# A change to a kernel

A Trainium2 kernel in raw Bass for eight cores. Each change is traced through the code before it is run; then its result is given, and at the end why.

## The inputs

The reference program's inputs, by name, type and shape, before any split over the cores:

~~~text
L0_attn_x: float32 [16, 512, 128]
L0_attn_ig_w: float32 [8, 16, 16]
L0_attn_ig_b: float32 [8, 16]
L0_attn_ag_w: float32 [8, 16, 16]
L0_attn_ag_b: float32 [8, 16]
L0_attn_a_param: float32 [128]
L0_ffn_wqkv: float32 [2, 128, 1536]
L0_ffn_q_scale: float32 [2, 64]
L0_ffn_k_scale: float32 [2, 64]
L0_ffn_wo: float32 [2, 512, 128]
L0_ffn_ln_g: float32 [2, 128]
L0_ffn_ln_b: float32 [2, 128]
L0_ffn_w1: float32 [2, 128, 682]
L0_ffn_b1: float32 [2, 682]
L0_ffn_w2: float32 [2, 341, 128]
L0_ffn_b2: float32 [2, 128]
~~~

## The kernel

This version passes the check below. Parts that the changes do not touch are left out, as marked.

~~~python
from contextlib import ExitStack
from itertools import count
import numpy as np
import concourse.bass as bass
from concourse import mybir
F32 = mybir.dt.float32
BF16 = mybir.dt.bfloat16
F32R = mybir.dt.float32r
ALU = mybir.AluOpType
ACT = mybir.ActivationFunctionType
AX = mybir.AxisListType
P = 128
CORES = 8
ALL_SEQS, TOKENS, DIM = 16, 512, 128
SEQS = ALL_SEQS // CORES
TPS = TOKENS // P
HEADS, DH, WINDOW = 8, 64, 64
INNER = HEADS * DH
# ... lines 19 to 24 left out
WIDE = SEQS * P
# ... lines 26 to 28 left out
SHIFT = dict(enumerate((-8.227, -3.286, -3.28, 0.671, 0.674), start=-1))
def start(n):
    return n + SHIFT[n // PASS]
UNIT, PAIR, BETWEEN, NORMS, ONCE = range(5)
PE_AT = {
    UNIT: dict(qk=(-0.274, -0.244), values=(-0.012, 0.656), turn_q=(0.857, 0.963), turn_k=(0.987, 0.97),
               scores=(1.513, 1.032), probs_0=(2.031, 1.77), probs_1=(2.297, 1.851), times_v0=(2.388, 2.002),
               times_v1=(2.636, 2.383), turn_o=(3.434, 2.595)),
    PAIR: dict(out_proj=3.683, mid=3.782, norm_T=4.411, hidden=4.713, down=4.974),
    BETWEEN: dict(x_T=5.76, gates=6.316, back=8.419),
    NORMS: dict(y0_T=9.682),
    ONCE: dict(bias_of_w1=2.693)}
ACT_AT = {
    UNIT: dict(squares=(-1.278, -1.247), values=(-1.006, -0.415), norms=(-0.577, -0.722), copy_q=(-0.017, -0.116),
               copy_k=(0.01, -0.086), exps_0=(1.11, 0.77), exps_1=(1.17, 0.907), copy_out=(2.188, 1.407)),
    PAIR: dict(hi=-2.692, mid_norm=3.169, copy_norm=3.261, gelu=3.594),
    BETWEEN: dict(copy_x=4.813, gate_tanh=5.581, decays=6.055, multiplier=6.58, prefixes=6.733),
    NORMS: dict(copy_y0=8.8),
# ... lines 47 to 65 stand in the diff
    PAIR: dict(store=17.01),
    BETWEEN: dict(),
    NORMS: dict(),
    ONCE: dict()}
BANK = dict(qk=(0, 6), values=5, turn_q=3, turn_k=7, scores=(7, 1), probs_0=4, probs_1=5, times_v=(4, 5), turn_o=3,
            out_proj=2, mid=2, norm_T=2, hidden=(2, 3, 7), down=1, x_T=4, gates=0, back=3, y0_T=1, bias_of_w1=2)
LOG_EXP, GELU_TANH, SQRT = "natural_log_exp_and_others", "gelu_and_others", "sqrt_and_others"
QK_SCALE = 8.0
EPS = 1e-5
MASKED = 1e25
HIGHEST = 3.0e38
C_IDENT, C_MASK, C_ROPE = 0, P, 3 * P
C_ALL = C_ROPE + 2 * TPS * 2 * DH
S_LNG, S_LNB, S_B1 = 0, LAYERS, 2 * LAYERS
S_GB = S_B1 + LAYERS * 2 * NCH
# ... lines 81 to 83 left out
def shape_constants():
# ... lines 85 to 99 left out
    scale = base[None, :] ** ((pos - TOKENS // 2) / float(WINDOW // 2))[:, None]
    cos, sin = np.cos(ang), np.sin(ang)
    rope = np.zeros((TOKENS, 2, 2, DH))
    for n, s in enumerate((-scale * QK_SCALE, 1.0 / scale)):
# ... lines 104 to 108 left out
class Unit:
    def __init__(self, n):
        self.n, self.par = n, n % 2
# ... lines 112 to 114 left out
class Pair:
    def __init__(self, m):
        self.m, self.n, self.par = m, SEQS * m, m % 2
# ... lines 118 to 123 left out
        self.begun = (self.call + 1) * TPS + self.tile
        self.ended = self.call * TPS + self.tile
        self.next = m + 1 if self.tile < TPS - 1 else m
def kinds_of(p):
    kinds = [PAIR] if p.m >= 0 else []
    if p.last and p.call < CALLS - 1:
        kinds += [BETWEEN, NORMS] if p.call >= 0 else [NORMS]
    return kinds + [ONCE] * (p.m == 0)
def in_order(when):
# ... lines 133 to 137 left out
    for u in map(Unit, range(UNITS)):
        for stage, after in when[UNIT].items():
            steps.append((start(u.n) + (after[u.par] if isinstance(after, tuple) else after), u.n, stage, u))
    return [(stage, u) for _, _, stage, u in sorted(steps, key=lambda step: step[:3])]
def due(value):
    return max(value, 0)
def build(nc, x_in, wqkv_in, wo_in, w1_in, w2_in, gate_in, small_in, consts, out):
    with ExitStack() as ctx:
        def sb(name, shape, dt=F32):
            return ctx.enter_context(nc.sbuf_tensor(name, shape, dt))
        def sem(name):
            return ctx.enter_context(nc.semaphore(name))
# ... lines 150 to 161 left out
        decay = sb("decay", [P, 8])
        root_bias = sb("root_bias", [P, 1])
        ones_bf = sb("ones_bf", [P, P], BF16)
        scratch = sb("scratch", [P, 8])
        primed = sb("primed", [P, 1])
        zero_col = sb("zero_col", [P, 1])
        one_col = sb("one_col", [P, 1])
        xs = sb("xs", [P, SEQS, TPS, DIM])
        Y = sb("Y", [P, SEQS, TOKENS + 1])
        Ym = sb("Ym", [P, SEQS, TOKENS + 1])
        hT = sb("hT", [P, 2, SEQS, P], F32R)
        hT_lo = sb("hT_lo", [P, 2, SEQS, P], F32R)
        sq = sb("sq", [P, 2 * INNER])
        rot = sb("rot", [P, 2, 2 * INNER])
        rsin = sb("rsin", [P, 2, 2 * INNER])
# ... lines 177 to 184 stand in the diff
        KT = sb("KT", [P, 4, SEQS, TPS, P])
        Vb = sb("Vb", [P, SEQS, TPS, HEADS, DH + 1])
        Va = sb("Va", [P, SEQS, TPS, HEADS, DH + 1])
        S = sb("S", [P, 2, 2, 4, P])
        mn = sb("mn", [P, 2, 8])
        PT = sb("PT", [P, 2, 2, 4, P])
        rinv = sb("rinv", [P, 2, 8])
        O = sb("O", [P, 2, HEADS, DH])
        OT = sb("OT", [P, 2, 4, SEQS, P])
        st6 = sb("st6", [P, SEQS, 6])
        mv = sb("mv", [P, SEQS, 2])
        nm = sb("nm", [P, SEQS])
        rs = sb("rs", [P, SEQS])
        nmr = sb("nmr", [P, SEQS])
        nb = sb("nb", [P, SEQS, DIM])
# ... lines 200 to 203 left out
        ymv = sb("ymv", [P, 2 * TPS, SEQS, 2])
        yrs = sb("yrs", [P, 2 * TPS, SEQS])
        yn = sb("yn", [P, SEQS, DIM])
        xst = sb("xst", [P, TPS, SEQS, 6])
        xmv = sb("xmv", [P, TPS, SEQS, 2])
        xrs = sb("xrs", [P, TPS, SEQS])
        xn = sb("xn", [P, SEQS, DIM])
        R_n = sb("R_n", [P, WIDE])
        R_gate = sb("R_gate", [P, 2, WIDE])
        R_m = sb("R_m", [P, WIDE])
# ... lines 214 to 220 left out
        ident = cst[:, C_IDENT:C_IDENT + P]
        twins = [ctx.enter_context(nc.psum_tensor(f"banks{2 * n}{2 * n + 1}", [P, 2, 512], F32)) for n in range(4)]
        banks = [twins[n // 2][:, n % 2] for n in range(8)]
        load_c, load_m, load_r0, load_r, load_2, load_wn, stored = (
            sem("load_c"), sem("load_m"), sem("load_r0"), sem("load_r"), sem("load_2"), sem("load_wn"), sem("stored"))
        load_w = [sem(f"load_w{n}") for n in range(3)]
        load_x = [sem(f"load_x{t}") for t in range(TPS)]
        moved = [[sem(f"moved_{s}_{t}") for t in range(TPS)] for s in range(SEQS)]
        set_p, set_d, set_b1, set_z, set_y = sem("set_p"), sem("set_d"), sem("set_b1"), sem("set_z"), sem("set_y")
        set_hi, set_lo, set_lo_v, set_lo_next = sem("set_hi"), sem("set_lo"), sem("set_lo_v"), sem("set_lo_next")
        set_rope, set_rope_2, set_rope_next, set_gb = (
            sem("set_rope"), sem("set_rope_2"), sem("set_rope_next"), sem("set_gb"))
        set_w1, set_dec = sem("set_w1"), sem("set_dec")
        pe_qk, pe_v, pe_qT, pe_kT = sem("pe_qk"), sem("pe_v"), sem("pe_qT"), sem("pe_kT")
# ... lines 235 to 241 stand in the diff
        dv_xst, dv_xag = sem("dv_xst"), sem("dv_xag")
        dv_gx, dv_G, dv_L = sem("dv_gx"), sem("dv_G"), sem("dv_L")
        dv_w, dv_S, dv_h, dv_x2 = sem("dv_w"), sem("dv_S"), sem("dv_h"), sem("dv_x2")
        dv_yst, dv_yag = sem("dv_yst"), sem("dv_yag")
        ac_hi, ac_sq, ac_ln, ac_rt, ac_rn, ac_v = (
            sem("ac_hi"), sem("ac_sq"), sem("ac_ln"), sem("ac_rt"), sem("ac_rn"), sem("ac_v"))
        ac_qT, ac_kT, ac_P, ac_OT = sem("ac_qT"), sem("ac_kT"), sem("ac_P"), sem("ac_OT")
        ac_nb, ac_mT, ac_gl = sem("ac_nb"), sem("ac_mT"), sem("ac_gl")
        ac_xT, ac_gate, ac_a, ac_m = sem("ac_xT"), sem("ac_gate"), sem("ac_a"), sem("ac_m")
# ... lines 251 to 259 stand in the diff
            return v, scale.broadcast_to([P, 2 * (tiles.stop - tiles.start), 2 * DH])
        scratch_turn = count()
        def settle(eng):
            if eng is nc.tensor:
                eng.matmul(banks[BANK["scores"][0]][:, 0:64], ones_bf[:], ones_bf[:, 0:64], start=True, stop=True)
            else:
                n = next(scratch_turn) % 8
                eng.memset(scratch[:, n:n + 1], 0.0)
        def halves(p):
            return (slice(0, HALF), p.cols), (slice(HALF, P), p.cols_up)
        def by_seq(pair_cols):
            return pair_cols.rearrange("p (s n) -> p s n", s=SEQS)
        block = ctx.enter_context(nc.Block())
        x_t = x_in.rearrange("s (t p) d -> p s t d", p=P)
# ... lines 274 to 277 left out
        def _(sp):
            def load_tile(t):
                sp.dma_start(xs[:, :, t, :], x_t[:, :, t, :]).then_inc(load_x[t], 16)
# ... lines 281 to 283 left out
            def load_rope(l, first, last, done):
                sp.dma_start(rope[:, l, first:last].rearrange("p t a n d -> p (t a n d)"),
                             consts[:, C_ROPE + ROPE_TILE * first:C_ROPE + ROPE_TILE * last]).then_inc(done, 16)
# ... lines 287 to 307 left out
            def move_values(u):
                done = moved[u.seq][u.tile]
                sp.wait_ge(ac_v, u.n + 1)
                sp.wait_ge(pe_O, due(2 * (u.n - PASS + SEQS + 1)))
                sp.dma_start(Va[0:64, u.seq, u.tile], Vb[0:64, u.seq, u.tile]).then_inc(done, 16)
                if u.tile < TPS - 1:
                    sp.dma_start(Va[64:128, u.seq, u.tile + 1], Vb[64:128, u.seq, u.tile]).then_inc(done, 16)
            def store(p):
                if p.last and p.call == CALLS - 1:
                    sp.wait_ge(dv_y, p.m + 1)
                    sp.dma_start(o_t[:, :, p.tile], xs[:, :, p.tile, :]).then_inc(stored, 16)
            stages = dict(move_values=move_values, store=store)
            for stage, u in in_order(SP_AT):
                stages[stage](u)
# ... lines 322 to 325 left out
        def _(pe):
# ... lines 327 to 329 left out
            def times_wqkv(o, u, n):
                cols = slice(INNER * n, INNER * (n + 1))
                hi, lo = hT[:, u.m % 2, u.seq], hT_lo[:, u.m % 2, u.seq]
                pe.matmul(o, hi, wqkv_hi[:, u.layer, cols], start=True, stop=False)
                pe.matmul(o, lo, wqkv_hi[:, u.layer, cols], start=False, stop=False)
                return pe.matmul(o, hi, wqkv_lo[:, u.layer, cols], start=False, stop=True)
            def qk(u):
                pe.wait_ge(po_lo, u.m + 1)
                for n, bank in enumerate(BANK["qk"]):
# ... lines 339 to 341 left out
                    read[bank] = (dv_rope, 2 * u.n + 1 + n)
# ... lines 343 to 349 left out
            def turn(bank, chunks, done, reader):
# ... lines 351 to 353 left out
                m.then_inc(done, 1)
                read[bank] = reader
            def turn_q(u):
                pe.wait_ge(po_add, 2 * u.n + 1)
                turn(BANK["turn_q"], [rot[:, u.par, P * c:P * (c + 1)] for c in range(4)], pe_qT, (ac_qT, u.n + 1))
            def turn_k(u):
                pe.wait_ge(po_k, u.n + 1)
                turn(BANK["turn_k"], [rot[:, u.par, P * c:P * (c + 1)] for c in range(4, 8)], pe_kT, (ac_kT, u.n + 1))
            def scores(u):
# ... lines 363 to 378 left out
                for bank in BANK["scores"]:
                    read[bank] = (dv_mn, 2 * u.n + 2)
            def probs_T(u, half):
                pe.wait_ge(po_S, 2 * u.n + 1 + half)
                turn(BANK[f"probs_{half}"], [S[:, u.par, half, j, :] for j in range(4)], pe_PT,
                     (ac_P, 2 * u.n + 1 + half))
            def times_v(u, half):
# ... lines 386 to 393 left out
                for h in range(4):
                    for w, v in enumerate((Va, Vb)):
                        keys = slice(64 * w, 64 * w + 64)
                        m = pe.matmul(banks[bank][keys, (DH + 1) * h:(DH + 1) * (h + 1)], PT[:, u.par, half, h, keys],
# ... lines 398 to 400 left out
            def turn_o(u):
                pe.wait_ge(dv_O, u.n + 1)
                o = O[:, u.par].rearrange("p h d -> p (h d)")
                turn(BANK["turn_o"], [o[:, P * c:P * (c + 1)] for c in range(4)], pe_OT, (ac_OT, u.n + 1))
            def out_proj(p):
# ... lines 406 to 409 left out
                for c in range(4):
                    m = pe.matmul(banks[bank][:, 0:WIDE], wo[:, p.layer, c, :], OT[:, p.par, c],
# ... lines 412 to 420 left out
            def hidden(p):
                pe.wait_ge(ac_mT, p.m + 1)
                pe.wait_ge(set_w1, 1)
                for c, (first, rows) in enumerate(CHUNKS):
                    bank = BANK["hidden"][c]
                    pe.wait_ge(*free(bank))
                    for n in (1, 0):
                        m = pe.matmul(banks[bank][0:rows, WIDE * n:WIDE * (n + 1)],
                                      w1[:, p.layer, HID * n + first:HID * n + first + rows], mT[:, p.par, :],
# ... lines 430 to 434 left out
            def down(p):
                bank = BANK["down"]
                pe.wait_ge(*free(bank))
                if not p.last:
                    for c in range(NCH):
                        rows = rows_down(c)
                        pe.wait_ge(dv_gg, NCH * p.m + c + 1)
                        m = pe.matmul(banks[bank][:, 0:WIDE], w2[0:rows, p.layer, c, :], gT[0:rows, p.par, c, :],
                                      start=(c == 0), stop=(c == NCH - 1))
                else:
                    for s in range(SEQS):
                        o = banks[bank][:, P * s:P * (s + 1)]
                        for c in range(NCH):
# ... lines 448 to 450 left out
                            pe.matmul(o, gT[0:rows, p.par, c, P * s:P * (s + 1)], w2[0:rows, p.layer, c, :],
# ... lines 452 to 454 left out
                m.then_inc(pe_w2, 1)
                read[bank] = (dv_y, p.m + 1)
            def bias_of_w1(p):
                bank = BANK["bias_of_w1"]
                pe.wait_ge(load_2, LOADS_2)
                pe.wait_ge(load_c, LOADS_C)
                pe.wait_ge(*free(bank))
                for l in range(LAYERS):
                    for n in range(2):
                        for c, (first, rows) in enumerate(CHUNKS):
                            col = (l * 2 + n) * NCH + c
                            m = pe.matmul(banks[bank][0:rows, 2 * col:2 * col + 1],
                                          w1[:, l, HID * n + first:HID * n + first + rows],
                                          small[:, S_LNB + l:S_LNB + l + 1], start=True, stop=True)
# ... lines 469 to 475 stand in the diff
                pe.wait_ge(ac_xT, p.ended + 1)
                pe.wait_ge(*free(bank))
                for n in (1, 0):
                    m = pe.matmul(banks[bank][:, WIDE * n:WIDE * (n + 1)], gate_w[:, n, :], R_n[:], start=True, stop=True)
                m.then_inc(pe_gate, 1)
                read[bank] = (ac_gate, p.ended + 1)
            def back(p):
                pe.wait_ge(dv_h, p.ended + 1)
# ... lines 484 to 490 stand in the diff
                          times_v0=lambda u: times_v(u, 0), times_v1=lambda u: times_v(u, 1), turn_o=turn_o,
                          out_proj=out_proj, norm_T=norm_T, bias_of_w1=bias_of_w1, x_T=x_T, gates=gates, back=back,
                          y0_T=y0_T)
            for stage, u in in_order(PE_AT):
                stages[stage](u)
        @block.scalar
        def _(act):
            def copy(out_, in_):
                return act.activation(out_, in_, ACT.Copy)
            loaded = [None]
            def tables(name):
                if loaded[0] != name:
                    act.preload_act_table_set(name)
                    loaded[0] = name
            def hi(p):
                if p.layer == 0:
                    act.wait_ge(ac_y0, p.call * TPS + p.tile + 1)
                else:
                    act.wait_ge(dv_y, p.m - TPS + 1)
                act.wait_ge(pe_v, due(SEQS * (p.m - 1)))
                copy(hT[:, p.par], Y[:, :, p.cols]).then_inc(ac_hi, 1)
            def squares(u):
                act.wait_ge(dv_sq, u.n)
                for n, bank in enumerate(BANK["qk"]):
                    act.wait_ge(pe_qk, 2 * u.n + 1 + n)
                    act.activation(sq[:, INNER * n:INNER * (n + 1)], banks[bank], ACT.Square).then_inc(ac_sq, 1)
            def norms(u):
                act.wait_ge(dv_sum, u.n + 1)
# ... lines 519 to 528 stand in the diff
                if u.n >= PASS:
                    act.wait_ge(moved[u.seq][u.tile], moves_done(u.tile, u.n // PASS))
                v = banks[BANK["values"]].rearrange("p (h d) -> p h d", h=HEADS)
                copy(Vb[:, u.seq, u.tile, :, 0:DH], v).then_inc(ac_v, 1)
            def copy_q(u):
                act.wait_ge(pe_qT, u.n + 1)
                act.wait_ge(pe_S, due(u.n - 2))
                copy(QT[:, :, u.n % 3, :], banks[BANK["turn_q"]].rearrange("p (c n) -> p c n", c=4)).then_inc(ac_qT, 1)
            def copy_k(u):
                act.wait_ge(pe_kT, u.n + 1)
                act.wait_ge(pe_S, due(u.n - PASS + SEQS + 1))
                copy(KT[:, :, u.seq, u.tile, :], banks[BANK["turn_k"]].rearrange("p (c n) -> p c n", c=4))\
                    .then_inc(ac_kT, 1)
            def exps(u, half):
                act.wait_ge(pe_PT, 2 * u.n + 1 + half)
                act.wait_ge(pe_O, due(2 * (u.n - 2) + 1 + half))
                tables(LOG_EXP)
                act.activation(PT[:, u.par, half].rearrange("p j n -> p (j n)"), banks[BANK[f"probs_{half}"]], ACT.Exp,
                               scale=-1.0).then_inc(ac_P, 1)
            def copy_out(u):
                act.wait_ge(pe_OT, u.n + 1)
                act.wait_ge(pe_wo, due(u.m - 1))
                copy(OT[:, u.m % 2, :, u.seq, :], banks[BANK["turn_o"]].rearrange("p (c n) -> p c n", c=4))\
                    .then_inc(ac_OT, 1)
            def mid_norm(p):
                act.wait_ge(po_nb, p.m + 1)
                act.wait_ge(pe_nT, p.m)
                for s in range(SEQS):
                    m = act.activation(nb[:, s, :], banks[BANK["mid"]][:, P * s:P * (s + 1)], ACT.Identity,
                                       scale=rs[:, s:s + 1], bias=nmr[:, s:s + 1])
                m.then_inc(ac_nb, 1)
            def copy_norm(p):
                act.wait_ge(pe_nT, p.m + 1)
                act.wait_ge(pe_h, due(NCH * (p.m - 1)))
                copy(mT[:, p.par, :], banks[BANK["norm_T"]][:, 0:WIDE]).then_inc(ac_mT, 1)
            def gelu(p):
                act.wait_ge(set_w1, 1)
                tables(GELU_TANH)
                for c, (_, rows) in enumerate(CHUNKS):
                    act.wait_ge(pe_h, NCH * p.m + c + 1)
                    act.wait_ge(dv_gg, due(NCH * (p.m - 2) + c + 1))
                    act.activation(gl[0:rows, p.par, c, :], banks[BANK["hidden"][c]][0:rows, WIDE:2 * WIDE], ACT.Gelu,
                                   bias=b1c[0:rows, p.layer, 1, c:c + 1]).then_inc(ac_gl, 1)
            def copy_x(p):
                act.wait_ge(pe_xT, p.ended + 1)
                act.wait_ge(pe_gate, p.ended)
                act.wait_ge(dv_gx, p.ended)
                copy(R_n[:], banks[BANK["x_T"]][:, 0:WIDE]).then_inc(ac_xT, 1)
            def gate_tanh(p):
                act.wait_ge(pe_gate, p.ended + 1)
                act.wait_ge(set_gb, 1)
                act.wait_ge(dv_gx, p.ended)
                act.wait_ge(dv_G, p.ended)
                tables(GELU_TANH)
                for n in (1, 0):
                    m = act.activation(R_gate[:, n, :], banks[BANK["gates"]][:, WIDE * n:WIDE * (n + 1)], ACT.Tanh,
                                       scale=0.5, bias=gate_bh[:, n:n + 1])
                m.then_inc(ac_gate, 1)
            def decays(p):
                act.wait_ge(ac_gate, p.ended + 1)
                act.wait_ge(set_dec, 1)
                act.wait_ge(po_nx, p.ended)
# ... lines 591 to 597 stand in the diff
                act.wait_ge(dv_L, p.ended + 1)
                act.wait_ge(dv_w, p.ended)
                tables(LOG_EXP)
                act.activation(R_rec[:], R_L[:].rearrange("p s n -> p (s n)"), ACT.Exp, scale=-1.0)
                act.wait_ge(dv_h, p.ended)
                act.activation(R_pc[:], R_L[:], ACT.Exp).then_inc(ac_pc, 1)
            def copy_y0(p):
                act.wait_ge(pe_y0, p.begun + 1)
                act.wait_ge(set_y, 1)
                if p.call >= 0:
                    act.wait_ge(po_lo, p.next + 1)
                    act.wait_ge(dv_r1, p.next - TPS + 1)
                for rows, cols in halves(p):
                    m = copy(Y[rows, :, cols], by_seq(banks[BANK["y0_T"]][rows, 0:WIDE]))
                m.then_inc(ac_y0, 1)
# ... lines 613 to 619 left out
            def half_bias(p):
                act.wait_ge(load_c, LOADS_C)
                act.activation(gate_bh[:], small[:, S_GB:S_GB + 2], ACT.Copy, scale=0.5).then_inc(set_gb, 1)
# ... lines 623 to 629 left out
            stages = dict(hi=hi, squares=squares, values=values, norms=norms, copy_q=copy_q, copy_k=copy_k,
# ... lines 631 to 635 left out
            for stage, u in in_order(ACT_AT):
                stages[stage](u)
        @block.gpsimd
        def _(pool):
# ... lines 640 to 642 left out
            pool.memset(root_bias[:], 8.0 * float(np.log(2.0)))
            pool.memset(half_neg[:], -0.5)
            pool.memset(Ym[:, :, 0:1], 0.0)
            pool.memset(R_G[:, :, 0:1], 0.0)
            pool.memset(KT[:, :, :, TPS - 1, WINDOW:P], 0.0)
            pool.memset(Vb[:, :, :, :, DH:DH + 1], 1.0)
            pool.memset(gT[:, :, NCH - 1], 1.0)
            pool.memset(Va[:, :, 0], 0.0).then_inc(set_p, 1)
            pool.wait_ge(set_p, 1)
            def lo(p):
                pool.wait_ge(ac_hi, p.m + 1)
                pool.tensor_tensor(hT_lo[:, p.par], Y[:, :, p.cols], hT[:, p.par], ALU.subtract).then_inc(po_lo, 1)
            def rotate(u, n):
                pool.wait_ge(dv_rope, 2 * u.n + 1 + n)
                heads = slice(HEADS * n, HEADS * (n + 1))
# ... lines 658 to 665 stand in the diff
                                   ALU.mult).then_inc(po_k, 1)
            def less(u, half):
                pool.wait_ge(dv_mn, 2 * u.n + 1 + half)
                s4 = S[:, u.par, half]
                least = mn[:, u.par, 4 * half:4 * half + 4].unsqueeze(2).broadcast_to([P, 4, P])
                pool.tensor_tensor(s4, s4, least, ALU.subtract).then_inc(po_S, 1)
            def inverse_std(p):
                pool.wait_ge(dv_ag, p.m + 1)
                pool.tensor_scalar(mv[:, :, 1], mv[:, :, 1], EPS, None, ALU.add).then_inc(po_ve, 1)
                pool.wait_ge(ac_nb, p.m)
                pool.tensor_scalar(nm[:], mv[:, :, 0], -1.0, None, ALU.mult)
                pool.wait_ge(po_ve, p.m + 1)
# ... lines 678 to 705 stand in the diff
                pool.tensor_tensor(R_gx[:], R_gx[:], R_m[:], ALU.mult).then_inc(po_nx, 1)
            def rope_1(p):
                pool.wait_ge(load_c, LOADS_C)
                pool.wait_ge(load_r, LOADS_R)
                v, scale = rope_and_scale(1, slice(0, TPS))
                pool.tensor_tensor(v, v, scale, ALU.mult).then_inc(set_rope_next, 1)
            def rope_rest(p):
                pool.wait_ge(load_c, LOADS_C)
                pool.wait_ge(load_r, LOADS_R)
                v, scale = rope_and_scale(0, slice(1, TPS))
                pool.tensor_tensor(v, v, scale, ALU.mult).then_inc(set_rope_2, 1)
            def rest_part(n):
                cols = slice(INNER * n, INNER * (n + 1))
# ... lines 719 to 727 stand in the diff
        @block.vector
        def _(dve):
            links = [0]
            def link(ins):
                links[0] += 1
                ins.then_inc(set_d, 1)
                dve.wait_ge(set_d, links[0])
            dve.memset(Y[:, :, 0:1], 0.0).then_inc(set_y, 1)
            def rope_of(u, n):
                dve.wait_ge((pe_qT, pe_kT)[n], due(u.n - 1))
                if n == 0:
                    dve.wait_ge(set_rope_next if u.layer else set_rope_2 if u.tile else set_rope, 1)
                dve.wait_ge(ac_sq, 2 * u.n + 1 + n)
                q3 = banks[BANK["qk"][n]].rearrange("p (h d) -> p h d", d=DH)
                for cs, buf in enumerate((rot, rsin)):
                    table = rope[:, u.layer, u.tile, cs, n, :].unsqueeze(1).broadcast_to([P, HEADS, DH])
                    m = dve.tensor_tensor(buf[:, u.par, 512 * n:512 * (n + 1)].rearrange("p (h d) -> p h d", d=DH),
# ... lines 745 to 768 stand in the diff
                mask = cst[:, C_MASK + (0 if u.tile == 0 else P):][:, 0:P]
                for h in range(4 * half, 4 * half + 4):
                    j, e = divmod(h, 2)
                    m = dve.tensor_tensor_reduce(
                        S[:, u.par, half, h % 4, :], banks[BANK["scores"][e]][:, P * j:P * (j + 1)], mask,
                        rn[:, u.n % 4, h:h + 1], HIGHEST, ALU.add, ALU.min, mn[:, u.par, h:h + 1])
                m.then_inc(dv_mn, 1)
            def weighted():
                first, second = BANK["times_v"]
                assert first % 2 == 0 and second == first + 1
                return twins[first // 2][:, :, 0:4 * (DH + 1)].rearrange("p b (h d) -> p b h d", h=4)
            def invert(u):
                dve.wait_ge(pe_O, 2 * u.n + 2)
                dve.wait_ge(dv_O, u.n - 1 if u.n else 0)
                dve.reciprocal(rinv[:, u.par].rearrange("p (b h) -> p b h", b=2), weighted()[:, :, :, DH])\
                    .then_inc(dv_ri, 1)
            def spread(u):
                dve.wait_ge(dv_ri, u.n + 1)
                dve.wait_ge(pe_OT, due(u.n - 1))
                inv = rinv[:, u.par].rearrange("p (b h) -> p b h", b=2).unsqueeze(3).broadcast_to([P, 2, 4, DH])
                dve.tensor_tensor(O[:, u.par].rearrange("p (b h) d -> p b h d", b=2), weighted()[:, :, :, 0:DH], inv,
                                  ALU.mult).then_inc(dv_O, 1)
            def residual(p):
                dve.wait_ge(pe_wo, p.m + 1)
                dve.wait_ge(pe_mid, due(p.next - TPS + 1))
                dve.wait_ge(dv_y, due(p.next - TPS + 1))
                for rows, cols in halves(p):
                    m = dve.tensor_tensor(Ym[rows, :, cols], by_seq(banks[BANK["out_proj"]][rows, 0:WIDE]),
                                          Y[rows, :, cols], ALU.add)
                m.then_inc(dv_r1, 1)
            def mid_stats(p):
# ... lines 800 to 812 left out
            def gated(p):
                for c, (_, rows) in enumerate(CHUNKS):
                    dve.wait_ge(ac_gl, NCH * p.m + c + 1)
                    dve.wait_ge(pe_w2, due(p.m - 1))
                    dve.scalar_tensor_tensor(
                        out=gT[0:rows, p.par, c, :], in0=banks[BANK["hidden"][c]][0:rows, 0:WIDE],
                        scalar=b1c[0:rows, p.layer, 0, c:c + 1], in1=gl[0:rows, p.par, c, :], op0=ALU.add, op1=ALU.mult)\
                        .then_inc(dv_gg, 1)
            def result(p):
                dve.wait_ge(pe_w2, p.m + 1)
                o = banks[BANK["down"]]
                if p.last:
                    x = xs[:, :, p.tile, :]
                    m = dve.scalar_tensor_tensor(out=x, in0=by_seq(o[:, 0:WIDE]), scalar=0.5, in1=x, op0=ALU.mult,
                                                 op1=ALU.add)
                else:
                    dve.wait_ge(po_lo, p.next + 1)
                    for rows, cols in halves(p):
                        m = dve.tensor_tensor(Y[rows, :, cols], by_seq(o[rows, 0:WIDE]), Ym[rows, :, cols], ALU.add)
                m.then_inc(dv_y, 1)
            def rest_wv(p):
                cols = slice(2 * INNER, 3 * INNER)
                dve.wait_ge(set_hi, 3)
                dve.tensor_tensor(wqkv_lo[:, 0, cols], w_in[:, cols], wqkv_hi[:, 0, cols], ALU.subtract)\
                    .then_inc(set_lo_v, 1)
            def rope_0(p):
                dve.wait_ge(load_c, LOADS_C)
                dve.wait_ge(load_r0, 16)
                v, scale = rope_and_scale(0, slice(0, 1))
                dve.tensor_tensor(v, v, scale, ALU.mult).then_inc(set_rope, 1)
            def rest_next(p):
                dve.wait_ge(set_hi, 4)
                dve.tensor_tensor(wqkv_lo[:, 1], w_in[:], wqkv_hi[:, 1], ALU.subtract).then_inc(set_lo_next, 1)
            def norm_of_w1(p):
                dve.wait_ge(set_b1, 1)
                n = LAYERS * 2 * NCH
                sums = banks[BANK["bias_of_w1"]][:, 0:2 * n].rearrange("p (n a) -> p n a", a=2)
                for c, (_, rows) in enumerate(CHUNKS):
                    dve.tensor_tensor(b1c[0:rows].rearrange("p l n c -> p (l n) c")[:, :, c],
                                      sums[0:rows, c:n:NCH, 0], small[0:rows, S_B1 + c:S_B1 + n:NCH], ALU.add)
                for l in range(LAYERS):
                    m = dve.tensor_scalar(w1[:, l], w1[:, l], small[:, S_LNG + l:S_LNG + l + 1], None, ALU.mult)
                m.then_inc(set_w1, 1)
            def least_a(p):
                dve.wait_ge(load_c, LOADS_C)
                link(dve.tensor_scalar(decay[:, 5:6], small[:, S_A:S_A + 1], -1.0, None, ALU.mult))
                dve.tensor_tensor(decay[:, 2:3], small[:, S_A:S_A + 1], decay[:, 5:6], ALU.min).then_inc(set_d, 1)
                links[0] += 1
            def softplus(p):
                dve.wait_ge(set_z, 1)
                z, w, sc, s2, q = (decay[:, n:n + 1] for n in (4, 5, 6, 7, 2))
                link(dve.tensor_scalar(w, z, 2.0, None, ALU.add))
                link(dve.reciprocal(w, w))
                link(dve.tensor_tensor(sc, z, w, ALU.mult))
                link(dve.tensor_tensor(s2, sc, sc, ALU.mult))
                link(dve.memset(q, 1.0 / 17))
                for n in range(15, 0, -2):
                    link(dve.tensor_scalar(q, q, s2, 1.0 / n, ALU.mult, ALU.add))
                link(dve.tensor_tensor(q, q, sc, ALU.mult))
                link(dve.tensor_scalar(w, small[:, S_A:S_A + 1], 0.0, None, ALU.max))
                link(dve.scalar_tensor_tensor(out=w, in0=q, scalar=2.0, in1=w, op0=ALU.mult, op1=ALU.add))
                link(dve.tensor_scalar(decay[:, 0:1], w, -4.0, None, ALU.mult))
                dve.tensor_scalar(decay[:, 1:2], w, -8.0, None, ALU.mult).then_inc(set_dec, 1)
            def stats(to, p, done):
                settle(dve)
                for s in range(SEQS):
                    m = dve.bn_stats(to[:, s, :], xs[:, s, p.tile, :])
                m.then_inc(done, 1)
            def aggregate(to, of, done):
                settle(dve)
                for s in range(SEQS):
                    m = dve.bn_aggr(to[:, s, :], of[:, s, :])
                m.then_inc(done, 1)
            def x_stats(p):
                dve.wait_ge(dv_y, p.m + 1)
                stats(xst[:, p.ended], p, dv_xst)
            def x_aggr(p):
                dve.wait_ge(dv_xst, p.ended + 1)
                aggregate(xmv[:, p.ended], xst[:, p.ended], dv_xag)
            def scan(to, of, add, first, done):
                for s in range(SEQS):
# ... lines 894 to 899 stand in the diff
                scan(R_G[:, :, p.cols_up], R_gate[:, 1, :], one_col, lambda s: R_G[:, s, before:before + 1], dv_G)
            def floor(p):
                dve.wait_ge(dv_G, p.ended + 1)
                dve.wait_ge(set_dec, 1)
                dve.wait_ge(ac_pc, p.ended)
                dve.tensor_scalar(R_L[:], R_G[:, :, p.cols], decay[:, 0:1], float(np.log(1e-7)), ALU.mult, ALU.max)\
                    .then_inc(dv_L, 1)
            def gated_x(p):
                dve.wait_ge(ac_gate, p.ended + 1)
                dve.wait_ge(dv_S, p.ended)
                dve.scalar_tensor_tensor(out=R_gx[:], in0=R_gate[:, 0, :], scalar=1.0, in1=R_n[:], op0=ALU.add,
                                         op1=ALU.mult).then_inc(dv_gx, 1)
            def weigh_2(p):
                dve.wait_ge(po_nx, p.ended + 1)
                dve.wait_ge(ac_pc, p.ended + 1)
                dve.tensor_tensor(R_gx[:], R_gx[:], R_rec[:], ALU.mult).then_inc(dv_w, 1)
            def sums(p):
                dve.wait_ge(dv_w, p.ended + 1)
                dve.wait_ge(dv_h, due(p.ended - 1))
                scan(R_S[:, p.par], R_gx, zero_col, lambda s: R_S[:, 1 - p.par, s, P - 1:P] if p.tile else 0.0, dv_S)
            def state(p):
                dve.wait_ge(dv_S, p.ended + 1)
                dve.wait_ge(pe_back, p.ended)
                dve.tensor_tensor(R_h[:], R_pc[:], R_S[:, p.par], ALU.mult).then_inc(dv_h, 1)
            def x2(p):
                dve.wait_ge(pe_back, p.ended + 1)
                x = xs[:, :, p.tile, :]
                dve.tensor_tensor(x, by_seq(banks[BANK["back"]][:, 0:WIDE]), x, ALU.add).then_inc(dv_x2, 1)
            def y_stats(p):
                dve.wait_ge(load_x[p.tile], 16)
                dve.wait_ge(dv_x2, due(p.ended + 1))
                stats(yst[:, p.begun], p, dv_yst)
            def y_aggr(p):
                dve.wait_ge(dv_yst, p.begun + 1)
# ... lines 934 to 943 stand in the diff
def kernel(L0_attn_x, L0_attn_ig_w, L0_attn_ig_b, L0_attn_ag_w, L0_attn_ag_b, L0_attn_a_param, L0_ffn_wqkv,
           L0_ffn_q_scale, L0_ffn_k_scale, L0_ffn_wo, L0_ffn_ln_g, L0_ffn_ln_b, L0_ffn_w1, L0_ffn_b1,
           L0_ffn_w2, L0_ffn_b2):
    import concourse.bacc as _bacc
    from concourse.bass_utils import run_bass_kernel_spmd as _run
    f = np.float32
    x = np.asarray(L0_attn_x, f)
    wo = np.ascontiguousarray(np.asarray(L0_ffn_wo, f).reshape(LAYERS, INNER // P, P, DIM).transpose(2, 0, 1, 3))
    w2 = np.zeros((LAYERS, NCH * P, DIM), f)
    w2[:, 0:HID] = np.asarray(L0_ffn_w2, f)
    w2[:, HID] = np.asarray(L0_ffn_b2, f)
    w2 = np.ascontiguousarray(w2.reshape(LAYERS, NCH, P, DIM).transpose(2, 0, 1, 3))
    b1 = np.zeros((LAYERS, 2, NCH * P), f)
    b1[:, :, 0:HID] = np.asarray(L0_ffn_b1, f).reshape(LAYERS, 2, HID)
    gate = np.zeros((P, 2, DIM), f)
    bw = DIM // HEADS
    for n, w in enumerate((L0_attn_ig_w, L0_attn_ag_w)):
        for i in range(HEADS):
# ... lines 962 to 984 left out
~~~

## The check

Each version is built for the chip and then run in the instruction-level simulator with its race detector on. The run must end, and the outputs must be finite and agree with the reference within bounds. A version can fail by a data race, a semaphore race, a deadlock, NaN or inf, wrong values, a read of memory that it has not written, or a refusal by the build. The simulator fills memory that was never written with NaN and refuses most reads of bytes that still belong to an earlier tile.

## Change 1, to the kernel above

~~~diff
--- before.py
+++ after.py
@@ -47,19 +47,19 @@
     ONCE: dict(round_wq=-133.572, round_wk=-41.347, round_wv=-16.994, round_next=1.21, half_bias=-28.971,
                exp_of_a=-47.999)}
 POOL_AT = {
-    UNIT: dict(rotate_q=(-0.504, -0.382), rotate_k=(0.039, -0.215), norm_k=(0.388, -0.113), less_0=(0.924, 0.783),
+    UNIT: dict(rotate_q=(-0.504, -0.382), rotate_k=(0.039, -0.215), refine=(0.3, -0.13), norm_k=(0.388, -0.113), less_0=(0.924, 0.783),
                less_1=(1.121, 0.936)),
     PAIR: dict(lo=-2.117, inverse_std=3.402),
-    BETWEEN: dict(x_norm=4.779, one_less=6.721, weigh=7.054),
-    NORMS: dict(y_norm=8.398),
+    BETWEEN: dict(x_std=4.779, weigh=7.054),
+    NORMS: dict(y_std=8.398),
     ONCE: dict(rest_wq=-22.0, rest_wk=-1.777, rope_rest=0.878, rope_1=2.692)}
 DVE_AT = {
-    UNIT: dict(rope_q=(-0.206, -0.237), rope_k=(0.295, 0.242), square_sums=(-0.18, -0.231), refine=(0.335, 0.422),
+    UNIT: dict(rope_q=(-0.206, -0.237), rope_k=(0.295, 0.242), square_sums=(-0.18, -0.231),
                row_least_0=(1.56, 1.121), row_least_1=(1.595, 1.126), invert=(2.131, 1.982), spread=(2.339, 2.068)),
     PAIR: dict(residual=3.635, mid_stats=3.67, mid_aggr=3.762, gated=4.582, result=4.894),
-    BETWEEN: dict(x_stats=4.942, x_aggr=5.017, sums_of_gate=6.667, floor=6.768, gated_x=7.637, weigh_2=7.82,
+    BETWEEN: dict(x_stats=4.942, x_aggr=5.017, x_norm=5.3, one_less=6.721, sums_of_gate=6.667, floor=6.768, gated_x=7.637, weigh_2=7.82,
                   sums=7.931, state=8.028, x2=8.269),
-    NORMS: dict(y_stats=8.3, y_aggr=8.426),
+    NORMS: dict(y_stats=8.3, y_aggr=8.426, y_norm=8.8),
     ONCE: dict(least_a=-22.304, rest_wv=-0.561, rope_0=-27.763, norm_of_w1=2.664, softplus=-2.407, rest_next=5.661)}
 SP_AT = {
     UNIT: dict(move_values=(-20.67, -19.8)),
@@ -177,8 +177,9 @@
         ss = sb("ss", [P, 2, 2 * HEADS])
         lns = sb("lns", [P, 2 * HEADS])
         rn0 = sb("rn0", [P, 2, 2 * HEADS])
-        rn0_2 = sb("rn0_2", [P, 2, 2 * HEADS])
+        half_rn2 = sb("half_rn2", [P, 2, 2 * HEADS])
         rv = sb("rv", [P, 2 * HEADS])
+        rest = sb("rest", [P, 2 * HEADS])
         rn = sb("rn", [P, 4, 2 * HEADS])
         half_neg = sb("half_neg", [P, SEQS])
         QT = sb("QT", [P, 4, 3, P])
@@ -235,7 +236,8 @@
         pe_S, pe_PT, pe_O, pe_OT, pe_wo = sem("pe_S"), sem("pe_PT"), sem("pe_O"), sem("pe_OT"), sem("pe_wo")
         pe_mid, pe_nT, pe_h, pe_w2 = sem("pe_mid"), sem("pe_nT"), sem("pe_h"), sem("pe_w2")
         pe_xT, pe_gate, pe_back, pe_y0 = sem("pe_xT"), sem("pe_gate"), sem("pe_back"), sem("pe_y0")
-        dv_rope, dv_sq, dv_sum, dv_rv, dv_rn = sem("dv_rope"), sem("dv_sq"), sem("dv_sum"), sem("dv_rv"), sem("dv_rn")
+        dv_rope, dv_sq, dv_sum = sem("dv_rope"), sem("dv_sq"), sem("dv_sum")
+        po_rv, po_rl, po_rn = sem("po_rv"), sem("po_rl"), sem("po_rn")
         dv_mn, dv_ri, dv_O = sem("dv_mn"), sem("dv_ri"), sem("dv_O")
         dv_r1, dv_st, dv_ag = sem("dv_r1"), sem("dv_st"), sem("dv_ag")
         dv_gg, dv_y = sem("dv_gg"), sem("dv_y")
@@ -251,9 +253,9 @@
         ac_pc, ac_y0 = sem("ac_pc"), sem("ac_y0")
         po_add, po_k, po_S, po_lo = sem("po_add"), sem("po_k"), sem("po_S"), sem("po_lo")
         po_ve, po_rs, po_nb = sem("po_ve"), sem("po_rs"), sem("po_nb")
-        po_xve, po_xrs, po_xn, po_yve, po_yrs, po_yn = (
-            sem("po_xve"), sem("po_xrs"), sem("po_xn"), sem("po_yve"), sem("po_yrs"), sem("po_yn"))
-        po_m, po_nx = sem("po_m"), sem("po_nx")
+        po_xve, po_xrs, po_yve, po_yrs = sem("po_xve"), sem("po_xrs"), sem("po_yve"), sem("po_yrs")
+        po_nx = sem("po_nx")
+        dv_xn, dv_yn, dv_m = sem("dv_xn"), sem("dv_yn"), sem("dv_m")
         def rope_and_scale(l, tiles):
             v = rope[:, l, tiles].rearrange("p t a n d -> p (t a) (n d)")
             scale = small[:, S_QK + l * 2 * DH:S_QK + (l + 1) * 2 * DH].unsqueeze(1)
@@ -469,7 +471,7 @@
                 m.then_inc(set_b1, 1)
                 read[bank] = (set_w1, 1)
             def x_T(p):
-                pe.wait_ge(po_xn, p.ended + 1)
+                pe.wait_ge(dv_xn, p.ended + 1)
                 turn(BANK["x_T"], [xn[:, s, :] for s in range(SEQS)], pe_xT, (ac_xT, p.ended + 1))
             def gates(p):
                 bank = BANK["gates"]
@@ -484,7 +486,7 @@
                 turn(BANK["back"], [R_h[:, s, :] for s in range(SEQS)], pe_back, (dv_x2, p.ended + 1))
             def y0_T(p):
                 pe.wait_ge(load_c, LOADS_C)
-                pe.wait_ge(po_yn, p.begun + 1)
+                pe.wait_ge(dv_yn, p.begun + 1)
                 turn(BANK["y0_T"], [yn[:, s, :] for s in range(SEQS)], pe_y0, (ac_y0, p.begun + 1))
             stages = dict(qk=qk, values=values, turn_q=turn_q, scores=scores, turn_k=turn_k, mid=mid,
                           probs_0=lambda u: probs_T(u, 0), probs_1=lambda u: probs_T(u, 1), down=down, hidden=hidden,
@@ -519,10 +521,10 @@
                 tables(LOG_EXP)
                 act.activation(lns[:], ss[:, u.par], ACT.Ln, scale=float(2.0 ** 16)).then_inc(ac_ln, 1)
                 act.wait_ge(ac_ln, u.n + 1)
-                act.wait_ge(dv_rn, due(u.n - 1))
+                act.wait_ge(po_rn, due(u.n - 1))
                 act.activation(rn0[:, u.par], lns[:], ACT.Exp, scale=-0.5, bias=root_bias[:]).then_inc(ac_rt, 1)
                 act.wait_ge(ac_rt, u.n + 1)
-                act.activation(rn0_2[:, u.par], rn0[:, u.par], ACT.Square).then_inc(ac_rn, 1)
+                act.activation(half_rn2[:, u.par], rn0[:, u.par], ACT.Square, scale=float(np.sqrt(0.5))).then_inc(ac_rn, 1)
             def values(u):
                 act.wait_ge(pe_v, u.n + 1)
                 act.wait_ge(pe_O, due(2 * (u.n - PASS + 1)))
@@ -591,7 +593,7 @@
                 tables(LOG_EXP)
                 act.activation(R_m[:], R_gate[:, 1, :], ACT.Exp, scale=decay[:, 1:2], bias=decay[:, 1:2]).then_inc(ac_a, 1)
             def multiplier(p):
-                act.wait_ge(po_m, p.ended + 1)
+                act.wait_ge(dv_m, p.ended + 1)
                 tables(SQRT)
                 act.activation(R_m[:], R_m[:], ACT.Sqrt, scale=-0.25).then_inc(ac_m, 1)
             def prefixes(p):
@@ -658,8 +660,16 @@
                 c4 = rot[:, u.par].rearrange("p (h f d) -> p h f d", f=2, d=DH // 2)
                 s4 = rsin[:, u.par].rearrange("p (h f d) -> p h f d", f=2, d=DH // 2)
                 pool.tensor_tensor(c4[:, heads], c4[:, heads], s4[:, heads, 1::-1, :], ALU.add).then_inc(po_add, 1)
+            def refine(u):
+                pool.wait_ge(ac_rn, u.n + 1)
+                pool.tensor_tensor(rv[:], half_rn2[:, u.par], ss[:, u.par], ALU.mult).then_inc(po_rv, 1)
+                pool.wait_ge(po_rv, u.n + 1)
+                pool.tensor_scalar(rest[:], rv[:], -1.0, 1.5, ALU.mult, ALU.add).then_inc(po_rl, 1)
+                pool.wait_ge(po_rl, u.n + 1)
+                pool.wait_ge(dv_mn, due(2 * (u.n - 3)))
+                pool.tensor_tensor(rn[:, u.n % 4], rest[:], rn0[:, u.par], ALU.mult).then_inc(po_rn, 1)
             def norm_k(u):
-                pool.wait_ge(dv_rn, u.n + 1)
+                pool.wait_ge(po_rn, u.n + 1)
                 pool.wait_ge(po_add, 2 * u.n + 2)
                 c3 = rot[:, u.par, INNER:2 * INNER].rearrange("p (h d) -> p h d", d=DH)
                 pool.tensor_tensor(c3, c3, rn[:, u.n % 4, HEADS:2 * HEADS].unsqueeze(2).broadcast_to([P, HEADS, DH]),
@@ -678,28 +688,16 @@
                 pool.tensor_tensor(rs[:], mv[:, :, 1], half_neg[:], ALU.pow).then_inc(po_rs, 1)
                 pool.wait_ge(po_rs, p.m + 1)
                 pool.tensor_tensor(nmr[:], nm[:], rs[:], ALU.mult).then_inc(po_nb, 1)
-            def normalise(to, p, k, mean_var, roots, ve, rs_done, done):
+            def inverse_stds(k, mean_var, roots, ve, rs_done):
                 pool.tensor_scalar(mean_var[:, :, 1], mean_var[:, :, 1], EPS, None, ALU.add).then_inc(ve, 1)
                 pool.wait_ge(ve, k + 1)
                 pool.tensor_tensor(roots, mean_var[:, :, 1], half_neg[:], ALU.pow).then_inc(rs_done, 1)
-                pool.wait_ge(rs_done, k + 1)
-                for s in range(SEQS):
-                    m = pool.tensor_scalar(to[:, s, :], xs[:, s, p.tile, :], mean_var[:, s, 0:1], roots[:, s:s + 1],
-                                           ALU.subtract, ALU.mult)
-                m.then_inc(done, 1)
-            def x_norm(p):
-                k = p.ended
-                pool.wait_ge(dv_xag, k + 1)
-                pool.wait_ge(pe_xT, k)
-                normalise(xn, p, k, xmv[:, k], xrs[:, k], po_xve, po_xrs, po_xn)
-            def y_norm(p):
-                k = p.begun
-                pool.wait_ge(dv_yag, k + 1)
-                pool.wait_ge(pe_y0, k)
-                normalise(yn, p, k, ymv[:, k], yrs[:, k], po_yve, po_yrs, po_yn)
-            def one_less(p):
-                pool.wait_ge(ac_a, p.ended + 1)
-                pool.tensor_scalar(R_m[:], R_m[:], 1.0, -1e-7, ALU.subtract, ALU.min).then_inc(po_m, 1)
+            def x_std(p):
+                pool.wait_ge(dv_xag, p.ended + 1)
+                inverse_stds(p.ended, xmv[:, p.ended], xrs[:, p.ended], po_xve, po_xrs)
+            def y_std(p):
+                pool.wait_ge(dv_yag, p.begun + 1)
+                inverse_stds(p.begun, ymv[:, p.begun], yrs[:, p.begun], po_yve, po_yrs)
             def weigh(p):
                 pool.wait_ge(ac_m, p.ended + 1)
                 pool.wait_ge(dv_gx, p.ended + 1)
@@ -719,9 +717,9 @@
                 pool.wait_ge(set_hi, n + 1)
                 pool.tensor_tensor(wqkv_lo[:, 0, cols], w_in[:, cols], wqkv_hi[:, 0, cols], ALU.subtract)\
                     .then_inc(set_lo, 1)
-            stages = dict(lo=lo, rotate_q=lambda u: rotate(u, 0), rotate_k=lambda u: rotate(u, 1), norm_k=norm_k,
+            stages = dict(lo=lo, refine=refine, rotate_q=lambda u: rotate(u, 0), rotate_k=lambda u: rotate(u, 1), norm_k=norm_k,
                           less_0=lambda u: less(u, 0), less_1=lambda u: less(u, 1), rope_1=rope_1, rope_rest=rope_rest,
-                          inverse_std=inverse_std, x_norm=x_norm, y_norm=y_norm, one_less=one_less, weigh=weigh,
+                          inverse_std=inverse_std, x_std=x_std, y_std=y_std, weigh=weigh,
                           rest_wq=lambda p: rest_part(0), rest_wk=lambda p: rest_part(1))
             for stage, u in in_order(POOL_AT):
                 stages[stage](u)
@@ -745,24 +743,15 @@
                                           q3, table, ALU.mult)
                 m.then_inc(dv_rope, 1)
             def square_sums(u):
-                dve.wait_ge(dv_rn, due(u.n - 1))
+                dve.wait_ge(po_rn, due(u.n - 1))
                 dve.wait_ge(ac_sq, 2 * u.n + 2)
                 dve.tensor_reduce(ss[:, u.par], sq[:].rearrange("p (h d) -> p h d", d=DH), AX.X, ALU.add)\
                     .then_inc(dv_sq, 1)
                 dve.wait_ge(dv_sq, u.n + 1)
                 dve.tensor_scalar(ss[:, u.par], ss[:, u.par], 1e-24, None, ALU.max).then_inc(dv_sum, 1)
-            def refine(u):
-                dve.wait_ge(ac_rn, u.n + 1)
-                dve.scalar_tensor_tensor(out=rv[:], in0=rn0_2[:, u.par], scalar=-0.5, in1=ss[:, u.par], op0=ALU.mult,
-                                         op1=ALU.mult).then_inc(dv_rv, 1)
-                dve.wait_ge(dv_rv, u.n + 1)
-                dve.wait_ge(dv_mn, due(2 * (u.n - 3)))
-                dve.wait_ge(po_k, due(u.n - 3))
-                dve.scalar_tensor_tensor(out=rn[:, u.n % 4], in0=rv[:], scalar=1.5, in1=rn0[:, u.par], op0=ALU.add,
-                                         op1=ALU.mult).then_inc(dv_rn, 1)
             def row_least(u, half):
                 dve.wait_ge(pe_S, u.n + 1)
-                dve.wait_ge(dv_rn, u.n + 1)
+                dve.wait_ge(po_rn, u.n + 1)
                 dve.wait_ge(pe_PT, due(2 * (u.n - 1)))
                 dve.wait_ge(load_m, 16)
                 settle(dve)
@@ -894,6 +883,22 @@
                     m = dve.tensor_tensor_scan(to[:, s, :], of[:, P * s:P * (s + 1)], add[:].broadcast_to([P, P]),
                                                first(s), ALU.add, ALU.add)
                 m.then_inc(done, 1)
+            def normalise(to, p, mean_var, roots, done):
+                for s in range(SEQS):
+                    m = dve.tensor_scalar(to[:, s, :], xs[:, s, p.tile, :], mean_var[:, s, 0:1], roots[:, s:s + 1],
+                                          ALU.subtract, ALU.mult)
+                m.then_inc(done, 1)
+            def x_norm(p):
+                dve.wait_ge(po_xrs, p.ended + 1)
+                dve.wait_ge(pe_xT, p.ended)
+                normalise(xn, p, xmv[:, p.ended], xrs[:, p.ended], dv_xn)
+            def y_norm(p):
+                dve.wait_ge(po_yrs, p.begun + 1)
+                dve.wait_ge(pe_y0, p.begun)
+                normalise(yn, p, ymv[:, p.begun], yrs[:, p.begun], dv_yn)
+            def one_less(p):
+                dve.wait_ge(ac_a, p.ended + 1)
+                dve.tensor_scalar(R_m[:], R_m[:], 1.0, -1e-7, ALU.subtract, ALU.min).then_inc(dv_m, 1)
             def sums_of_gate(p):
                 before = p.cols.start
                 dve.wait_ge(ac_gate, p.ended + 1)
@@ -934,10 +939,10 @@
                 aggregate(ymv[:, p.begun], yst[:, p.begun], dv_yag)
             stages = dict(rope_q=lambda u: rope_of(u, 0), rope_k=lambda u: rope_of(u, 1), square_sums=square_sums,
                           row_least_0=lambda u: row_least(u, 0), row_least_1=lambda u: row_least(u, 1), invert=invert,
-                          spread=spread, mid_stats=mid_stats, refine=refine, result=result, gated=gated,
+                          spread=spread, mid_stats=mid_stats, result=result, gated=gated,
                           residual=residual, mid_aggr=mid_aggr, rest_wv=rest_wv, rope_0=rope_0, rest_next=rest_next,
                           norm_of_w1=norm_of_w1, least_a=least_a, softplus=softplus, x_stats=x_stats, x_aggr=x_aggr,
-                          gated_x=gated_x, sums_of_gate=sums_of_gate, floor=floor, weigh_2=weigh_2, sums=sums,
+                          x_norm=x_norm, y_norm=y_norm, one_less=one_less, gated_x=gated_x, sums_of_gate=sums_of_gate, floor=floor, weigh_2=weigh_2, sums=sums,
                           state=state, x2=x2, y_stats=y_stats, y_aggr=y_aggr)
             for stage, u in in_order(DVE_AT):
                 stages[stage](u)
~~~

### Trace

**Step 1. The hunks.**
- Schedule tables: `refine` goes from DVE_AT to POOL_AT at (0.3, -0.13). `x_norm`, `y_norm` and `one_less` go to DVE (5.3, 8.8, 6.721). Pool gets `x_std` and `y_std` at the old times 4.779 and 8.398.
- Buffers: `rn0_2` becomes `half_rn2`, and `rest` [P, 16] is new, 64 bytes per partition.
- Semaphores: out are dv_rv, dv_rn, po_xn, po_yn, po_m; in are po_rv, po_rl, po_rn, dv_xn, dv_yn, dv_m.
- PE: `x_T` and `y0_T` wait on dv_xn and dv_yn.
- ACT: `norms` waits po_rn and squares with scale sqrt(0.5); `multiplier` waits dv_m.
- Pool: new `refine`; `norm_k` waits po_rn; `inverse_stds` ends after the pow.
- DVE: `square_sums` and `row_least` wait po_rn; `normalise`, `x_norm`, `y_norm`, `one_less` are added; stage dicts are updated.

**Step 2. Arithmetic of refine.** Old: rv = -0.5·rn0²·ss, rn = (rv + 1.5)·rn0. New: half_rn2 = (√0.5·rn0)² = 0.5·rn0²; rv = half_rn2·ss; rest = -rv + 1.5; rn = rest·rn0. These agree up to rounding. All operands are [P, 16] fp32 in SBUF, legal for Pool. No PSUM operand moved to Pool.

**Step 3. First reads in refine.** Unit 0: `pool.wait_ge(ac_rn, 1)` follows Square, which follows ac_rt (rn0) and, through ac_ln and `dv_sum`, the clamped ss. `po_rv` ≥ 1 stands before rv is read, and `po_rl` ≥ 1 before rest is read. Every byte has a writer and a wait.

**Step 4. Overwrites around refine.** Unit 5 uses parity 1. ACT waits po_rn ≥ 4, so unit 3's last product is done, and with it the rv product that read half_rn2 and ss. `square_sums(5)` has the same wait. rv(4) was read before po_rl reached 5, which refine(4) itself awaited. Is rest(4) still being read when refine(5) writes it? norm_k(4) sits at 4.388 plus shift, refine(5) at 4.87, and norm_k(4) waits po_rn ≥ 5. The same holds for even units: norm_k(5) at 4.887, refine(6) at 6.3.

Slot rn[5 % 4] = 1 was read by row_least(1) and norm_k(1). `dv_mn` ≥ 2·(5−3) = 4 covers both halves of unit 1. The dropped po_k wait follows from it: norm_k(1) → turn_k → copy_k → scores → row_least(1). For units 0 to 2 `due` gives 0 and the slots are fresh. For unit 31 the wait is dv_mn ≥ 56, ending unit 27.

**Step 5. Can refine stall Pool in a cycle?** Take an odd unit k+1, k even. refine is at k+0.87, before less_0(k) at k+0.924. It needs norms(k+1) on ACT (k+0.278) and square_sums(k+1) on DVE (k+0.769). DVE reaches that before row_least(k) at k+1.56, so it does not depend on less(k). For an even unit u, rotate_k(u) at u+0.039 already waits for rope_k(u), which DVE issues after square_sums(u). The po_rn waits of row_least concern the same unit, whose refine stands before its less. No cycle.

**Step 6. y_norm in the opening.** Pair −2 (n = −4): y_stats −3.927, y_aggr −3.801 on DVE, y_std −3.829 on Pool, y_norm −3.427 on DVE, y0_T −2.545 on PE. Between y_aggr and y_norm DVE runs rope_q(0) at −3.492 and square_sums(0) at −3.466. They need squares(0) on ACT at −4.564, before copy_y0(−2) at −3.427. Pool's rotate_q(0), −3.79, comes after y_std.

ACT's squares(1), −3.533, waits for qk(1) on PE at −2.53, just behind y0_T(−2) at −2.545. Does this close a ring? y0_T needs y_norm(−2), which needs no squares(1). It does not.

Pair −1: y_norm −1.427, y_std −1.829. Pool must first pass less_0(0) and less_1(0), which need row_least(0) at −1.726 and −1.691, ahead of y_norm on DVE.

**Step 7. x_norm, first pair of the phase.** p.m = 4, start 4.72: x_aggr 9.737, x_std 9.499, x_norm 10.02, x_T 10.48. Pool before x_std needs rope_q(13) at 9.483 and row_least(11) at 8.84, both earlier on DVE. ACT's copy_x at 9.533 holds back everything behind it, so DVE before 10.02 must need nothing later on ACT. rope_k(13) (9.962) needs squares(13) at 8.473; invert(11) (9.702) needs exps(11) at 8.627. PE before x_T includes qk(14) at 10.446, which needs bank 6 freed by rope_k(13), ahead of x_norm. No ring. `pe_xT` ≥ 1 for the second pair waits for x_T at 10.48, far before 12.02.

**Step 8. one_less.** Pair 4: ACT decays 10.775, DVE one_less 11.441, ACT multiplier 11.3, DVE floor 11.488, ACT prefixes 11.453. ACT waits at multiplier for dv_m, DVE waits at one_less for ac_a, which precedes multiplier. floor's ac_pc ≥ 0 is the previous pair's. gelu(5) on ACT (10.314) stands before decays(4), but its hidden(5) on PE needs residual(5), mid_aggr(5) at 10.482 and gelu(5) itself no DVE work after 11.441. R_m is written by ACT, rewritten after ac_a, and read after dv_m. The earlier weigh's read is covered by decays' `po_nx` wait.

**Step 9. Late y_norm.** Pair 6: y_std 17.118, y_norm 17.52. In front on DVE are rope_q(17) 17.434 and square_sums(17) 17.44, needing squares(17) at 16.424. Pool before y_std has refine(16) 16.971 and norm_k(16) 17.059, fed by square_sums(16) at 16.491. `pe_y0` ≥ 6 needs y0_T(5) at 16.402. Pair 7: y_std 19.118 follows less_1(17) 18.607, fed by row_least(17) near 18.8, before y_norm 19.52. All close.

**Step 10. Data of the DVE normalise.** The Trainium skill's Vector page warns that the pipeline drain does not make a same-engine read-after-write safe. Mean: bn_aggr writes it, Pool awaits dv_xag, then DVE awaits `po_xrs`; so it has landed. The roots come with the same wait. xs was awaited by x_stats through dv_y, and by y_stats through load_x and dv_x2. xn and yn are rewritten only after pe_xT and pe_y0. The shapes [P, 1] and [P, 128] fit.

**Step 11. Build side.** One semaphore is added net; the visible names stay below the 256 on the core, of which some are reserved. `half_rn2` replaces the only printed users of `rn0_2`. Each semaphore has one incrementing site. Lines 363 to 378 of `scores` are left out and untouched.

**Step 12. Weighing.** No fault was found. The riskiest new access is Pool's write of rn[:, u.n % 4] beside DVE's scalar reads, closed by `pool.wait_ge(dv_mn, due(2 * (u.n - 3)))`; next is the DVE stall at y_norm, closed by the stage order. The forecast is that this version passes.

Verdict before the run: it passes the check (chance of passing: 89 in 100).

### Result

The version passed the check.

## Why change 1 passed

A near version produced NaN or inf:

~~~text
NonfiniteError: rinv has 512 nonfinite elements, 0.78125%
~~~

From that version to this one:

~~~diff
--- before.py
+++ after.py
@@ -180,5 +180,5 @@
         half_rn2 = sb("half_rn2", [P, 2, 2 * HEADS])
         rv = sb("rv", [P, 2 * HEADS])
-        rv_less = sb("rv_less", [P, 2 * HEADS])
+        rest = sb("rest", [P, 2 * HEADS])
         rn = sb("rn", [P, 4, 2 * HEADS])
         half_neg = sb("half_neg", [P, SEQS])
@@ -665,8 +665,8 @@
                 pool.tensor_tensor(rv[:], half_rn2[:, u.par], ss[:, u.par], ALU.mult).then_inc(po_rv, 1)
                 pool.wait_ge(po_rv, u.n + 1)
-                pool.tensor_scalar(rv_less[:], rv[:], -1.5, None, ALU.add).then_inc(po_rl, 1)
+                pool.tensor_scalar(rest[:], rv[:], -1.0, 1.5, ALU.mult, ALU.add).then_inc(po_rl, 1)
                 pool.wait_ge(po_rl, u.n + 1)
                 pool.wait_ge(dv_mn, due(2 * (u.n - 3)))
-                pool.tensor_tensor(rn[:, u.n % 4], rv_less[:], rn0[:, u.par], ALU.mult).then_inc(po_rn, 1)
+                pool.tensor_tensor(rn[:, u.n % 4], rest[:], rn0[:, u.par], ALU.mult).then_inc(po_rn, 1)
             def norm_k(u):
                 pool.wait_ge(po_rn, u.n + 1)
~~~

The place most easily broken is the sign of `rn`. The removed DVE code formed (1.5 − 0.5·`rn0`²·`ss`)·`rn0`. In the new one `half_rn2` makes `rv` about 0.5, and `pool.tensor_scalar(rest[:], rv[:], -1.0, 1.5, ALU.mult, ALU.add)` gives about +1, so `rn` stays positive.

The near version computed `rv` − 1.5, about −1, and stored `rn` with the opposite sign. Between q and k the two signs cancel: `norm_k` scales k by `rn`, and `row_least` scales the scores by q's `rn`. The mask meets only one of them. Read as (score + mask)·`rn` (likely operand order), masked entries turn hugely negative, `ALU.min` selects them, and `exps` leaves weight only there.

In tile 0 the masked keys likely meet the part of `Va` that only `pool.memset(Va[:, :, 0], 0.0)` wrote, ones column included. The denominator is 0 and `dve.reciprocal` gives inf, hence "rinv has 512 nonfinite elements". The percentage implies 65536 elements, not the 2048 of the printed [P, 2, 8]: `spread` reads `rinv` broadcast to [P, 2, 4, DH]. The rule comes from the code and the message. The mask's layout stands in left-out lines.

On a chip. No chip run of this version is shown, and a pass in the simulator leaves that open.

The trace in hindsight. The forecast was right. Step 2 decided it: it expands both formulas and finds them equal, which fixes the sign, though it does not follow the sign on to the mask. Step 11's "Each semaphore has one incrementing site" holds of the six new semaphores; of all of them it is not true, since `set_d` is incremented both in `link` and in `least_a`. Step 4's chain passes through `scores`, whose waits are left out, and its unit 31 rests on an unprinted `UNITS`; the times in steps 6 to 9 rest on an unprinted `PASS`, taken as 8. The pass settles in the simulator the doubts on stage order in steps 5 to 9 and on slot reuse in step 4. Step 12 ranks the `rn` slot write as riskiest, while the near version failed on the sign.

To carry over. When a fused refinement is split into separate multiplies and adds, carry the sign of the result through to every use, above all where a mask is added before the scaling and a minimum follows.
